# A change to a kernel

A Trainium2 kernel in Tile for eight cores. Each change is traced through the code before it is run; then its result is given, and at the end why.

## The inputs

From the reference program:

~~~python
kernel_name = 'mk_seq_postln_d1_jaxref_r4_5de41b'
~~~

The reference program's inputs, by name, type and shape, before any split over the cores:

~~~text
L0_attn_embedded: bfloat16 [8, 512, 256]
L0_attn_Wq: bfloat16 [256, 256]
L0_attn_bq: bfloat16 [256]
L0_attn_Wk: bfloat16 [256, 256]
L0_attn_bk: bfloat16 [256]
L0_attn_Wv: bfloat16 [256, 256]
L0_attn_bv: bfloat16 [256]
L0_attn_gamma: bfloat16 [256]
L0_attn_beta: bfloat16 [256]
L0_ffn_w1_w: bfloat16 [1024, 256]
L0_ffn_w1_s: bfloat16 [1024]
L0_ffn_w2_w: bfloat16 [1024, 256]
L0_ffn_w2_s: bfloat16 [1024]
L0_ffn_h1_w: bfloat16 [1024, 1024]
L0_ffn_h1_s: bfloat16 [1024]
L0_ffn_h2_w: bfloat16 [1024, 1024]
L0_ffn_h2_s: bfloat16 [1024]
L0_ffn_w3_w: bfloat16 [256, 1024]
L0_ffn_w3_s: bfloat16 [256]
~~~

## The kernel

This version passes the check below.

~~~python
import concourse.bass as bass
from concourse import mybir
from concourse.masks import make_identity
BF = mybir.dt.bfloat16
F32 = mybir.dt.float32
ACT = mybir.ActivationFunctionType
ALU = mybir.AluOpType
AX = mybir.AxisListType
def input_shard_spec():
    return {"L0_attn_embedded": (("core_a", "core_b", "hbm"), None, None)}
def kernel(tc, ins, outs):
    nc = tc.nc
    out = outs[0]
    x_d = ins["L0_attn_embedded"][0]
    SC = 1.0 / float(512.0 ** 0.5)
    EPS = 1e-5
    from contextlib import ExitStack
    with ExitStack() as es:
        cp = es.enter_context(tc.sbuf_pool(name="consts", bufs=1))
        wp = es.enter_context(tc.sbuf_pool(name="weights", bufs=1))
        ap_ = es.enter_context(tc.sbuf_pool(name="acts", bufs=1))
        pp = es.enter_context(tc.sbuf_pool(name="probs", bufs=4))
        tp = es.enter_context(tc.sbuf_pool(name="tmp", bufs=2))
        ps_s = es.enter_context(tc.psum_pool(name="ps_s", bufs=3))
        ps_t = es.enter_context(tc.psum_pool(name="ps_t", bufs=3))
        ps_a = es.enter_context(tc.psum_pool(name="ps_a", bufs=1))
        ps_m = es.enter_context(tc.psum_pool(name="ps_m", bufs=1))
        ET = mybir.EngineType
        es.enter_context(tc.manual_schedule(engines={ET.PE, ET.Activation, ET.DVE, ET.Pool, ET.SP}))
        wz = cp.tile([128, 512], BF, name="wz")
        nc.vector.memset(wz[:], 0.0)
        def warm(n=1):
            wm = ps_m.tile([128, 256], F32, name="mm")
            for _ in range(n):
                nc.tensor.matmul(wm[:], wz[:, 0:128], wz[:, 0:256], start=True, stop=True)
        warm(18)
        wqP = wp.tile([128, 2, 16, 32], BF, name="wqP")
        wkP = wp.tile([128, 2, 16, 32], BF, name="wkP")
        nc.gpsimd.memset(wqP[:], 0.0)
        nc.vector.memset(wkP[:], 0.0)
        def wload(name, d, rows, cols):
            t = wp.tile([128, cols // 128, rows], BF, name=name)
            nc.sync.dma_start_transpose(out=t[:], in_=d)
            return t
        xT = wload("xT", x_d, 512, 256)
        wqT = wload("wqT", ins["L0_attn_Wq"][:, :], 256, 256)
        wkT = wload("wkT", ins["L0_attn_Wk"][:, :], 256, 256)
        wvT = wload("wvT", ins["L0_attn_Wv"][:, :], 256, 256)
        w1T = wload("w1T", ins["L0_ffn_w1_w"][:, :], 1024, 256)
        w2T = wload("w2T", ins["L0_ffn_w2_w"][:, :], 1024, 256)
        h1T = wload("h1T", ins["L0_ffn_h1_w"][:, :], 1024, 1024)
        h2T = wload("h2T", ins["L0_ffn_h2_w"][:, :], 1024, 1024)
        w3T = wload("w3T", ins["L0_ffn_w3_w"][:, :], 256, 1024)
        brow = cp.tile([1, 2, 16, 32], BF, name="brow")
        nc.vector.memset(brow[:], 0.0)
        nc.vector.memset(brow[:, 1, :, 16:17], 1.0)
        nc.scalar.dma_start(out=brow[:, 0, :, 0:16], in_=ins["L0_attn_bq"][:].rearrange("(o h d) -> o h d", o=1, d=16))
        nc.scalar.dma_start(out=brow[:, 1, :, 0:16], in_=ins["L0_attn_bk"][:].rearrange("(o h d) -> o h d", o=1, d=16))
        bvb = cp.tile([128, 256], BF, name="bvb")
        nc.scalar.dma_start(out=bvb[:], in_=ins["L0_attn_bv"][:].partition_broadcast(128))
        x_sb = ap_.tile([128, 4, 256], BF, name="x_sb")
        scr = cp.tile([16, 128], BF, name="scr")
        s1r = cp.tile([128, 1024], BF, name="s1r")
        s2r = cp.tile([128, 1024], BF, name="s2r")
        gam = cp.tile([128, 256], BF, name="gam")
        bet = cp.tile([128, 256], BF, name="bet")
        w3s = cp.tile([128, 256], BF, name="w3s")
        ident = cp.tile([128, 128], BF, name="ident")
        make_identity(nc, ident[:])
        one1 = cp.tile([1, 1], BF, name="one1")
        nc.vector.memset(one1[:], 1.0)
        mps = [cp.tile([128, 4, 32], BF, name="mpad%d" % i) for i in range(4)]
        for m_ in mps:
            nc.vector.memset(m_[:], 0.0)
        vone = cp.tile([128, 32], BF, name="vone")
        nc.vector.memset(vone[:], 0.0)
        nc.vector.memset(vone[:, 16:17], 1.0)
        mhalf = cp.tile([128, 1], F32, name="mhalf")
        nc.vector.memset(mhalf[:], -0.5)
        def padw(P_, T_, eng):
            o, i = P_[:, :, :, 0:16], T_[:].rearrange("p a (h d) -> p a h d", d=16)
            if eng is nc.scalar:
                eng.copy(o, i)
            else:
                eng.tensor_copy(o, i)
        bps = ps_m.tile([128, 8], F32, name="mm")
        for j in range(2):
            for g in range(4):
                nc.tensor.matmul(bps[:, 4 * j + g:4 * j + g + 1],
                                 brow[:, j, 4 * g:4 * g + 4, :].rearrange("p h d -> p (h d)"), one1[:],
                                 start=True, stop=True)
        bcol = cp.tile([128, 8], F32, name="bcol")
        nc.vector.tensor_copy(bcol[:], bps[:])
        scol = cp.tile([128, 16], F32, name="scol")
        def mk_scol():
            sps = ps_m.tile([128, 16], BF, name="mm")
            nc.tensor.transpose(sps[:], scr[:], ident[0:16, 0:16])
            nc.vector.tensor_copy(scol[:], sps[:])
        qT = ap_.tile([128, 4, 512], BF, name="qT")
        kT = ap_.tile([128, 4, 512], BF, name="kT")
        qA = ap_.tile([128, 4, 512], BF, name="qA")
        vF = ap_.tile([128, 4, 16, 32], BF, name="vF")
        vZ = ap_.tile([128, 4, 16, 32], BF, name="vZ")
        nc.gpsimd.memset(vF[:], 0.0)
        nc.gpsimd.memset(vF[:, :, :, 16:17], 1.0)
        nc.gpsimd.memset(vZ[:], 0.0)
        nc.gpsimd.dma_start(out=x_sb[:], in_=x_d.rearrange("(t p) c -> p t c", p=128))
        nc.gpsimd.dma_start(out=s1r[:], in_=ins["L0_ffn_w1_s"][:].partition_broadcast(128))
        nc.gpsimd.dma_start(out=s2r[:], in_=ins["L0_ffn_w2_s"][:].partition_broadcast(128))
        for i, n in enumerate(["h1_s", "h2_s"]):
            nc.gpsimd.dma_start(out=scr[8 * i:8 * i + 8, :], in_=ins["L0_ffn_" + n][:].rearrange("(a b) -> a b", b=128))
        nc.gpsimd.dma_start(out=gam[:], in_=ins["L0_attn_gamma"][:].partition_broadcast(128))
        nc.gpsimd.dma_start(out=bet[:], in_=ins["L0_attn_beta"][:].partition_broadcast(128))
        nc.gpsimd.dma_start(out=w3s[:], in_=ins["L0_ffn_w3_s"][:].partition_broadcast(128))
        def proj_qk(dst, wP, j, g, pool, nm, eng):
            p = pool.tile([128, 512], F32, name=nm)
            for a in range(2):
                nc.tensor.matmul(p[:], wP[:, a, 4 * g:4 * g + 4, :].rearrange("p h d -> p (h d)"), xT[:, a, :],
                                 start=(a == 0), stop=(a == 1))
            bias = bcol[:, 4 * j + g:4 * j + g + 1]
            if eng is nc.scalar:
                nc.scalar.activation(dst[:, g, :], p[:], ACT.Identity, bias=bias)
            else:
                nc.vector.tensor_scalar(out=dst[:, g, :], in0=p[:], scalar1=bias, scalar2=None, op0=ALU.add)
        def proj_half(dst, wP, j, g, f):
            c = slice(256 * f, 256 * f + 256)
            p = ps_t.tile([128, 256], F32, name="st")
            for a in range(2):
                nc.tensor.matmul(p[:], wP[:, a, 4 * g:4 * g + 4, :].rearrange("p h d -> p (h d)"), xT[:, a, c],
                                 start=(a == 0), stop=(a == 1))
            nc.scalar.activation(dst[:, g, c], p[:], ACT.Identity, bias=bcol[:, 4 * j + g:4 * j + g + 1])
        def proj_v(kt):
            p = ps_t.tile([128, 256], F32, name="st")
            for a in range(2):
                nc.tensor.matmul(p[:], xT[:, a, kt * 128:(kt + 1) * 128], wvT[:, a, :], start=(a == 0), stop=(a == 1))
            vr = tp.tile([128, 256], BF, name="vr")
            nc.scalar.copy(vr[:], p[:])
            h = lambda t: t.rearrange("p (h d) -> p h d", d=16)
            nc.gpsimd.tensor_tensor(out=vZ[:, kt, :, 0:16], in0=h(vr[:]), in1=h(bvb[:]), op=ALU.add)
            nc.gpsimd.tensor_copy(vF[:, kt, :, 0:16], vZ[:, kt, :, 0:16])
        def s_head(u, hh):
            g, qt = divmod(u, 4)
            r = slice(32 * hh, 32 * hh + 32)
            s = ps_s.tile([128, 512], F32, name="s")
            nc.tensor.matmul(s[:], qT[r, g, qt * 128:(qt + 1) * 128], kT[r, g, :], start=True, stop=True)
            nc.vector.tensor_reduce(out=mps[u % 4][:, hh, 16:17], in_=s[:], axis=AX.X, op=ALU.max, negate=True)
        def q_part(u):
            g, qt = divmod(u, 4)
            c = slice(qt * 128, qt * 128 + 128)
            p = ps_m.tile([128, 128], F32, name="mm")
            nc.tensor.matmul(p[:], mps[u % 4][:].rearrange("p h d -> p (h d)"), ident[:], start=True, stop=False)
            nc.tensor.matmul(p[:], ident[:], qT[:, g, c], start=False, stop=True)
            nc.scalar.copy(qA[:, g, c], p[:])
        avs = [None] * 4
        Ps = {}
        def t_head(u, hh):
            g, qt = divmod(u, 4)
            c = slice(qt * 128, qt * 128 + 128)
            if hh == 0:
                Ps[u] = pp.tile([128, 4, 4, 128], BF, name="P")
            r = slice(32 * hh, 32 * hh + 32)
            st = ps_t.tile([128, 4, 128], F32, name="st")
            for kt in range(4):
                nc.tensor.matmul(st[:, kt, :], kT[r, g, kt * 128:(kt + 1) * 128], qA[r, g, c], start=True, stop=True)
            nc.scalar.activation(Ps[u][:, hh], st[:], ACT.Exp, scale=SC)
        def quad(si, u, hs):
            tiles = []
            for i in si:
                uu, hh = divmod(i, 4)
                g, qt = divmod(uu, 4)
                r = slice(32 * hh, 32 * hh + 32)
                s_ = ps_s.tile([128, 512], F32, name="s")
                nc.tensor.matmul(s_[:], qT[r, g, qt * 128:(qt + 1) * 128], kT[r, g, :], start=True, stop=True)
                tiles.append((uu, hh, s_))
            if hs:
                g, qt = divmod(u, 4)
                c = slice(qt * 128, qt * 128 + 128)
                if hs[0] == 0:
                    Ps[u] = pp.tile([128, 4, 4, 128], BF, name="P")
                sts = [ps_t.tile([128, 4, 128], F32, name="st") for _ in hs]
                for kt in range(4):
                    for hh, st in zip(hs, sts):
                        r = slice(32 * hh, 32 * hh + 32)
                        nc.tensor.matmul(st[:, kt, :], kT[r, g, kt * 128:(kt + 1) * 128], qA[r, g, c], start=True, stop=True)
                for hh, st in zip(hs, sts):
                    nc.scalar.activation(Ps[u][:, hh], st[:], ACT.Exp, scale=SC)
            for uu, hh, s_ in tiles:
                nc.vector.tensor_reduce(out=mps[uu % 4][:, hh, 16:17], in_=s_[:], axis=AX.X, op=ALU.max, negate=True)
        Pms = {}
        def mask(u):
            g, qt = divmod(u, 4)
            Pms[u] = pp.tile([128, 4, 128], BF, name="Pm")
            nc.gpsimd.affine_select(out=Pms[u][:], in_=Ps[u][:, :, qt, :], pattern=[[0, 4], [-1, 128]],
                                    compare_op=ALU.is_ge, fill=0.0, base=0, channel_multiplier=1)
        def av_part(u):
            g, qt = divmod(u, 4)
            if qt == 0:
                avs[g] = ps_a.tile([128, 512], F32, name="av")
            av = avs[g]
            c = slice(qt * 128, qt * 128 + 128)
            P, Pm = Ps.pop(u), Pms.pop(u)
            mms = [(kt, "F" if kt > qt else "1", False) for kt in range(4)] + [(qt, "Z", True)]
            for n, (kt, w, masked) in enumerate(mms):
                for hh in range(4):
                    r = slice(32 * hh, 32 * hh + 32)
                    W = vone[:] if w == "1" else (vF if w == "F" else vZ)[:, kt, 4 * g + hh, :]
                    nc.tensor.matmul(av[r, c], W, Pm[:, hh, :] if masked else P[:, hh, kt, :],
                                     start=(n == 0), stop=(n == 4), skip_group_check=True)
        x1 = ap_.tile([128, 4, 256], BF, name="x1")
        x1T = ap_.tile([128, 2, 512], BF, name="x1T")
        xb = ap_.tile([128, 4, 256], F32, name="xb")
        def stats(src):
            st6 = tp.tile([128, 6], F32, name="st6")
            mv = tp.tile([128, 2], F32, name="mv")
            rs = tp.tile([128, 1], F32, name="rs")
            nc.vector.bn_stats(st6[:], src)
            nc.vector.bn_aggr(mv[:], st6[:])
            nc.vector.tensor_scalar(out=rs[:], in0=mv[:, 1:2], scalar1=EPS, scalar2=None, op0=ALU.add)
            nc.gpsimd.tensor_tensor(out=rs[:], in0=rs[:], in1=mhalf[:], op=ALU.pow)
            return mv, rs
        def z_steps(g):
            fast = g > 0
            T = {}
            def tr():
                T["zt"] = tp.tile([128, 16, 32], F32, name="zt")
                nc.vector.transpose(out=T["zt"][:], in_=avs[g][:].rearrange("p (t j) -> p j t", j=16))
            def rec():
                T["rd"] = tp.tile([128, 16, 1], F32, name="rd")
                nc.vector.reciprocal(T["rd"][:], T["zt"][:, :, 16:17])
            eng = nc.vector if fast else nc.gpsimd
            def mul():
                T["y"] = tp.tile([128, 16, 16], F32, name="y")
                eng.tensor_tensor(out=T["y"][:], in0=T["zt"][:, :, 0:16], in1=T["rd"][:].to_broadcast([128, 16, 16]), op=ALU.mult)
                T["yf"] = T["y"][:].rearrange("p j d -> p (j d)")
            def add():
                eng.tensor_tensor(out=T["yf"], in0=T["yf"], in1=x_sb[:, g, :], op=ALU.add)
            def mkstats(key, nm):
                def bn():
                    T["st6"] = tp.tile([128, 6], F32, name="st6")
                    nc.vector.bn_stats(T["st6"][:], T[key])
                def agg():
                    T["mv"] = tp.tile([128, 2], F32, name="mv")
                    nc.vector.bn_aggr(T["mv"][:], T["st6"][:])
                def rs():
                    T["rs"] = tp.tile([128, 1], F32, name="rs")
                    nc.vector.tensor_scalar(out=T["rs"][:], in0=T["mv"][:, 1:2], scalar1=EPS, scalar2=None, op0=ALU.add)
                    nc.gpsimd.tensor_tensor(out=T["rs"][:], in0=T["rs"][:], in1=mhalf[:], op=ALU.pow)
                def nmr():
                    T["nm"] = tp.tile([128, 1], F32, name="nm")
                    nc.vector.scalar_tensor_tensor(out=T["nm"][:], in0=T["mv"][:, 0:1], scalar=-1.0, in1=T["rs"][:],
                                                   op0=ALU.mult, op1=ALU.mult)
                return [bn, agg, rs] + ([nmr] if nm else [])
            def yn():
                T["yn"] = tp.tile([128, 256], F32, name="yn")
                T["ynf"] = T["yn"][:]
            def n1f():
                yn()
                nc.vector.scalar_tensor_tensor(out=T["ynf"], in0=T["yf"], scalar=T["mv"][:, 0:1], in1=gam[:],
                                               op0=ALU.subtract, op1=ALU.mult)
            def n2f():
                nc.vector.scalar_tensor_tensor(out=T["ynf"], in0=T["ynf"], scalar=T["rs"][:], in1=xb[:, g, :],
                                               op0=ALU.mult, op1=ALU.add)
            def n3f():
                nc.vector.tensor_scalar(out=x1[:, g, :], in0=T["ynf"], scalar1=T["mv"][:, 0:1], scalar2=T["rs"][:],
                                        op0=ALU.subtract, op1=ALU.mult)
            def n1s():
                yn()
                nc.scalar.activation(T["ynf"], T["yf"], ACT.Identity, bias=T["nm"][:], scale=T["rs"][:])
            def n2s():
                nc.gpsimd.tensor_tensor(out=T["ynf"], in0=T["ynf"], in1=gam[:], op=ALU.mult)
                nc.gpsimd.tensor_tensor(out=T["ynf"], in0=T["ynf"], in1=xb[:, g, :], op=ALU.add)
            def n3s():
                nc.scalar.activation(x1[:, g, :], T["ynf"], ACT.Identity, bias=T["nm"][:], scale=T["rs"][:])
            def pt():
                T["p"] = ps_m.tile([128, 2, 128], BF, name="mm")
                for a in range(2):
                    nc.tensor.transpose(T["p"][:, a, :], x1[:, g, a * 128:(a + 1) * 128], ident[:])
            def cp_():
                nc.scalar.copy(x1T[:, :, g * 128:(g + 1) * 128], T["p"][:])
            def nop():
                pass
            N = [nop]
            if fast:
                return ([tr, rec, mul, add] + mkstats("yf", False) + N + [n1f, n2f] + mkstats("ynf", False) + N * 2
                        + [n3f] + N * 3 + [pt, cp_])
            return ([tr, rec, mul, add] + N * 2 + mkstats("yf", True)[:3] + N + mkstats("yf", True)[3:] + N + [n1s, n2s] + N * 2
                    + mkstats("ynf", True)[:3] + N + mkstats("ynf", True)[3:] + N + [n3s] + N + [pt, cp_])
        hA = ap_.tile([128, 8, 512], BF, name="hA")
        hB = ap_.tile([128, 8, 512], BF, name="hB")
        mine = ap_.tile([128, 4, 256], BF, name="mine")
        w1S = wp.tile([128, 2, 1024], BF, name="w1S")
        w2S = wp.tile([128, 2, 1024], BF, name="w2S")
        def l1(tk, ots, pool, nm):
            w = tk.stop - tk.start
            n = len(ots)
            T = {}
            def mm():
                T["ab"] = pool.tile([128, 2, n, w], F32, name=nm)
                for j, W in enumerate((w1S, w2S)):
                    for i, ot in enumerate(ots):
                        for a in range(2):
                            nc.tensor.matmul(T["ab"][:, j, i, :], W[:, a, ot * 128:ot * 128 + 128], x1T[:, a, tk],
                                             start=(a == 0), stop=(a == 1))
            def act():
                T["t"] = tp.tile([128, n, w], F32, name="si", bufs=3)
                nc.scalar.activation(T["t"][:], T["ab"][:, 0], ACT.Tanh, scale=0.5)
            def dve():
                T["u"] = tp.tile([128, n, w], F32, name="su", bufs=3)
                nc.vector.scalar_tensor_tensor(out=T["u"][:], in0=T["t"][:], scalar=1.0, in1=T["ab"][:, 0],
                                               op0=ALU.add, op1=ALU.mult)
            def pool_():
                nc.vector.scalar_tensor_tensor(out=hA[:, ots[0]:ots[0] + n, tk], in0=T["ab"][:, 1], scalar=0.5, in1=T["u"][:],
                                               op0=ALU.mult, op1=ALU.mult)
            return [mm, act, dve, pool_]
        def l1e(tk, ots, pool, nm):
            n, w = len(ots), tk.stop - tk.start
            T = {}
            def mm():
                T["ab"] = pool.tile([128, 2, n, w], F32, name=nm)
                for j, W in enumerate((w1S, w2S)):
                    for i, ot in enumerate(ots):
                        for a in range(2):
                            nc.tensor.matmul(T["ab"][:, j, i, :], W[:, a, ot * 128:ot * 128 + 128], x1T[:, a, tk],
                                             start=(a == 0), stop=(a == 1))
            def ev():
                T["c"] = tp.tile([128, 2, n, w], BF, name="eab", bufs=2)
                nc.scalar.copy(T["c"][:], T["ab"][:])
            def act():
                T["t"] = tp.tile([128, n, w], BF, name="et", bufs=2)
                nc.scalar.activation(T["t"][:], T["c"][:, 0], ACT.Tanh, scale=0.5)
            def pool_():
                T["u"] = tp.tile([128, n, w], BF, name="eu", bufs=2)
                nc.gpsimd.tensor_scalar(out=T["u"][:], in0=T["t"][:], scalar1=0.5, scalar2=0.5, op0=ALU.mult, op1=ALU.add)
                nc.gpsimd.tensor_tensor(out=T["u"][:], in0=T["u"][:], in1=T["c"][:, 0], op=ALU.mult)
            def dve():
                nc.vector.tensor_tensor(out=hA[:, ots[0]:ots[0] + n, tk], in0=T["c"][:, 1], in1=T["u"][:], op=ALU.mult)
            return [mm, ev, act, pool_, dve]
        def hid(f, src, W, dst, so, o2):
            tk = slice(f * 256, f * 256 + 256)
            p = ps_t.tile([128, 2, 256], F32, name="st")
            for i in range(2):
                ot = 2 * o2 + i
                for k in range(8):
                    nc.tensor.matmul(p[:, i, :], W[:, k, ot * 128:ot * 128 + 128], src[:, k, tk], start=(k == 0), stop=(k == 7))
            for i in range(2):
                ot = 2 * o2 + i
                nc.scalar.activation(dst[:, ot, tk], p[:, i, :], ACT.Gelu, scale=scol[:, so + ot:so + ot + 1])
        hP = ap_.tile([128, 8, 256], BF, name="hP")
        def hid_pre(g, q):
            p = ps_s.tile([128, 2, 128], F32, name="s") if g == 0 else ps_t.tile([128, 2, 128], F32, name="st")
            for i in range(2):
                for k in range(8):
                    nc.tensor.matmul(p[:, i, :], h1T[:, k, (2 * q + i) * 128:(2 * q + i) * 128 + 128],
                                     hA[:, k, 128 * g:128 * g + 128], start=(k == 0), stop=(k == 7))
            (nc.scalar.copy if g == 0 else nc.vector.tensor_copy)(hP[:, 2 * q:2 * q + 2, 128 * g:128 * g + 128], p[:])
        def hid_g(g, q, pool, nm):
            tk = slice(128 * g, 128 * g + 128)
            p = pool.tile([128, 2, 128], F32, name=nm)
            for i in range(2):
                for k in range(8):
                    nc.tensor.matmul(p[:, i, :], h2T[:, k, (2 * q + i) * 128:(2 * q + i) * 128 + 128],
                                     hB[:, k, tk], start=(k == 0), stop=(k == 7))
            for i in range(2):
                ot = 2 * q + i
                nc.scalar.activation(hA[:, ot, tk], p[:, i, :], ACT.Gelu, scale=scol[:, 8 + ot:9 + ot])
        def gelu_pre(q):
            for ot in (2 * q, 2 * q + 1):
                nc.scalar.activation(hB[:, ot, 0:256], hP[:, ot, :], ACT.Gelu, scale=scol[:, ot:ot + 1])
        w3S = wp.tile([128, 8, 256], BF, name="w3S")
        def w3_mm(o, g, ks):
            if ks[0] == 0:
                nc.tensor.matmul(o[:], ident[:], x1[:, g, :], start=True, stop=False)
            for k in ks:
                nc.tensor.matmul(o[:], hA[:, k, g * 128:g * 128 + 128], w3S[:, k, :], start=False, stop=(k == 7))
        def w3_fin(os_, gs):
            st6 = [tp.tile([128, 6], F32, name="st6") for _ in gs]
            mv = [tp.tile([128, 2], F32, name="mv") for _ in gs]
            rs = [tp.tile([128, 1], F32, name="rs") for _ in gs]
            R = range(len(gs))
            for i in R:
                nc.vector.bn_stats(st6[i][:], os_[i][:])
            for i in R:
                nc.vector.bn_aggr(mv[i][:], st6[i][:])
            for i in R:
                nc.vector.tensor_scalar(out=rs[i][:], in0=mv[i][:, 1:2], scalar1=EPS, scalar2=None, op0=ALU.add)
            for i in R:
                nc.gpsimd.tensor_tensor(out=rs[i][:], in0=rs[i][:], in1=mhalf[:], op=ALU.pow)
            for i in R:
                nc.vector.tensor_scalar(out=mine[:, gs[i], :], in0=os_[i][:], scalar1=mv[i][:, 0:1], scalar2=rs[i][:],
                                        op0=ALU.subtract, op1=ALU.mult)
        every = ap_.tile([128, 8, 4, 256], BF, name="every")
        def send(g0, n):
            dst = every[:, :, g0:g0 + n, :]
            with tc.collective(replica_groups=[list(range(8))], shared_outs=[dst], sems=1) as cc:
                (recv,) = cc.sems
                cc.remote_dma_broadcast_einops(dst.rearrange("p r t c -> p r (t c)"),
                                               mine[:, g0:g0 + n, :].rearrange("p t c -> p (t c)"),
                                               remote_sem=recv, repeat="R p f -> S p R f")
                cc.wait_inc(recv, 16, acquire=[dst])
            for g in range(g0, g0 + n):
                nc.sync.dma_start(out=out[:, 128 * g:128 * g + 128, :].rearrange("r p c -> p r c"), in_=every[:, :, g, :])
        padw(wqP, wqT, nc.vector)
        padw(wkP, wkT, nc.vector)
        proj_qk(qT, wqP, 0, 0, ps_s, "s", nc.scalar)
        p0 = ps_t.tile([128, 512], F32, name="st")
        for a in range(2):
            nc.tensor.matmul(p0[:], wkP[:, a, 0:4, :].rearrange("p h d -> p (h d)"), xT[:, a, :], start=(a == 0), stop=(a == 1))
        nc.vector.tensor_scalar(out=kT[:, 0, 0:256], in0=p0[:, 0:256], scalar1=bcol[:, 4:5], scalar2=None, op0=ALU.add)
        nc.scalar.activation(kT[:, 0, 256:512], p0[:, 256:512], ACT.Identity, bias=bcol[:, 4:5])
        for hh in range(4):
            s_head(0, hh)
        proj_v(0)
        for hh in range(4):
            s_head(1, hh)
            if hh == 1:
                q_part(0)
                proj_v(1)
        s_head(2, 0)
        s_head(2, 1)
        later = [[] for _ in range(64 + 40)]
        for i, kt in ((0, 2), (2, 3)):
            later[i].append(lambda kt=kt: proj_v(kt))
        for i, g, d in ((1, 1, 1), (10, 2, 3), (24, 3, 3)):
            for n in range(4):
                dst, wP, j, f = (kT, wkP, 1, n) if n < 2 else (qT, wqP, 0, n - 2)
                later[i + d * n].append(lambda dst=dst, wP=wP, j=j, g=g, f=f: proj_half(dst, wP, j, g, f))
        later[22].append(mk_scol)
        for q in range(16):
            j, a, hf = q // 8, (q // 4) % 2, q % 4
            later[8 + 2 * q].append(lambda j=j, a=a, c=slice(256 * hf, 256 * hf + 256): nc.gpsimd.tensor_tensor(
                out=(w1S, w2S)[j][:, a, c], in0=(w1T, w2T)[j][:, a, c], in1=(s1r, s2r)[j][:, c], op=ALU.mult))
        for g in range(4):
            later[12 * g].append(lambda g=g: nc.gpsimd.tensor_tensor(
                out=xb[:, g, :], in0=x_sb[:, g, :], in1=bet[:], op=ALU.add))
        def fold3(k):
            nc.gpsimd.tensor_tensor(out=w3S[:, k, :], in0=w3T[:, k, :], in1=w3s[:], op=ALU.mult)
        E0, H0, E1 = (44, 46, 48, 50), (55, 57, 59, 61), (56, 58, 60, 62)
        zend = []
        for g in range(4):
            base = 16 * g + 18
            st = z_steps(g)
            while (base + len(st) - 2) % 4 != 2:
                st.insert(-2, lambda: None)
            for i, f in enumerate(st):
                later[base + i].append(f)
            zend.append(base + i)
        for p, s0 in enumerate(E0):
            for d, f in zip((0, 0, 1, 2, 4), l1e(slice(0, 128), [2 * p, 2 * p + 1], ps_s, "s")):
                later[s0 + d].append(f)
        for p, s0 in enumerate(H0):
            later[s0].append(lambda p=p: hid_pre(0, p))
        for p, s0 in enumerate(E1):
            for i, f in enumerate(l1(slice(128, 256), [2 * p, 2 * p + 1], ps_s, "s")):
                later[s0 + i].append(f)
        last = 72
        assert len(later) > max(zend)
        WARM = (0, 0)
        for u in range(18):
            for d in range(2):
                i0 = 4 * u + 2 * d + 10
                if WARM[0] <= u < WARM[1]:
                    warm(2)
                quad([i for i in (i0, i0 + 1) if i < 64], u, [2 * d, 2 * d + 1] if u < 16 else [])
                if d == 0 and u + 1 < 16:
                    q_part(u + 1)
                if d == 1 and u < 16:
                    mask(u)
                if d == 1 and 1 <= u <= 16:
                    av_part(u - 1)
                for f in later[4 * u + 2 * d] + later[4 * u + 2 * d + 1]:
                    f()
        for l in later[72:last]:
            for f in l:
                f()
        fl = [f for l in later[max(last, 72):] for f in l]
        def nxt(n):
            for _ in range(n):
                if fl:
                    fl.pop(0)()
        def l1g(g, p, pool=ps_s, nm="s"):
            for f in l1(slice(128 * g, 128 * g + 128), [2 * p, 2 * p + 1], pool, nm):
                f()
        for q in range(4):
            hid_pre(1, q)
            gelu_pre(q)
            nxt((4, 3, len(fl) - 2, 0)[q])
        for p in range(4):
            l1g(2, p, *((ps_s, "s") if p < 3 else (ps_t, "st")))
        nxt(99)
        for k in range(8):
            fold3(k)
        for o2 in range(4):
            hid(0, hB, h2T, hA, 8, o2)
            l1g(3, o2)
        def w3_all(g):
            o = ps_s.tile([128, 256], F32, name="s")
            w3_mm(o, g, range(8))
            w3_fin([o], [g])
            send(g, 1)
        w3_all(0)
        for o2 in range(4):
            hid(1, hA, h1T, hB, 0, o2)
        w3_all(1)
        for q in range(4):
            hid_g(2, q, ps_t, "st")
        hid_g(3, 0, ps_t, "st")
        w3_all(2)
        for q in range(1, 4):
            hid_g(3, q, ps_t, "st")
        w3_all(3)
~~~

## The check

Each version is built for the chip and then run in the instruction-level simulator with its race detector on. The run must end, and the outputs must be finite and agree with the reference within bounds. A version can fail by a data race, a semaphore race, a deadlock, NaN or inf, wrong values, a read of memory that it has not written, or a refusal by the build. The simulator fills memory that was never written with NaN and refuses most reads of bytes that still belong to an earlier tile. Tile gives a tile its slot at its first write; tiles of one tag take their slots in the order in which the code first writes them, while other ready work may be reordered; a deadlock over slots is found when the kernel is built.

## Change 1, to the kernel above

~~~diff
--- before.py
+++ after.py
@@ -177,7 +177,8 @@
                 c = slice(qt * 128, qt * 128 + 128)
                 if hs[0] == 0:
                     Ps[u] = pp.tile([128, 4, 4, 128], BF, name="P")
-                sts = [ps_t.tile([128, 4, 128], F32, name="st") for _ in hs]
+                late = not si and hs[0] == 2
+                sts = [(ps_s if late else ps_t).tile([128, 4, 128], F32, name="s" if late else "st") for _ in hs]
                 for kt in range(4):
                     for hh, st in zip(hs, sts):
                         r = slice(32 * hh, 32 * hh + 32)
@@ -347,12 +348,12 @@
                 nc.scalar.activation(dst[:, ot, tk], p[:, i, :], ACT.Gelu, scale=scol[:, so + ot:so + ot + 1])
         hP = ap_.tile([128, 8, 256], BF, name="hP")
         def hid_pre(g, q):
-            p = ps_s.tile([128, 2, 128], F32, name="s") if g == 0 else ps_t.tile([128, 2, 128], F32, name="st")
+            p = ps_t.tile([128, 2, 128], F32, name="st")
             for i in range(2):
                 for k in range(8):
                     nc.tensor.matmul(p[:, i, :], h1T[:, k, (2 * q + i) * 128:(2 * q + i) * 128 + 128],
                                      hA[:, k, 128 * g:128 * g + 128], start=(k == 0), stop=(k == 7))
-            (nc.scalar.copy if g == 0 else nc.vector.tensor_copy)(hP[:, 2 * q:2 * q + 2, 128 * g:128 * g + 128], p[:])
+            nc.vector.tensor_copy(hP[:, 2 * q:2 * q + 2, 128 * g:128 * g + 128], p[:])
         def hid_g(g, q, pool, nm):
             tk = slice(128 * g, 128 * g + 128)
             p = pool.tile([128, 2, 128], F32, name=nm)
@@ -434,7 +435,7 @@
                 out=xb[:, g, :], in0=x_sb[:, g, :], in1=bet[:], op=ALU.add))
         def fold3(k):
             nc.gpsimd.tensor_tensor(out=w3S[:, k, :], in0=w3T[:, k, :], in1=w3s[:], op=ALU.mult)
-        E0, H0, E1 = (44, 46, 48, 50), (55, 57, 59, 61), (56, 58, 60, 62)
+        E0, H0, E1 = (44, 46, 48, 50), (56, 58, 60, 62), (57, 59, 61, 63)
         zend = []
         for g in range(4):
             base = 16 * g + 18
@@ -451,7 +452,7 @@
             later[s0].append(lambda p=p: hid_pre(0, p))
         for p, s0 in enumerate(E1):
             for i, f in enumerate(l1(slice(128, 256), [2 * p, 2 * p + 1], ps_s, "s")):
-                later[s0 + i].append(f)
+                later[s0].append(f)
         last = 72
         assert len(later) > max(zend)
         WARM = (0, 0)
~~~

### Trace

1. The diff, hunk by hunk:
- `quad`: `late = not si and hs[0] == 2`. The two score tiles of a late call come from `ps_s` tag "s" instead of `ps_t` tag "st". Shape stays [128, 4, 128] F32, 2048 bytes per partition.
- `hid_pre`: group 0 moves from `ps_s` to `ps_t`, and its evacuation from `nc.scalar.copy` to `nc.vector.tensor_copy`.
- `H0` becomes 56, 58, 60, 62 and `E1` becomes 57, 59, 61, 63.
- The `E1` loop appends all four functions of `l1` at `s0`, not at `s0 + i`.

2. When is `late` true? In the main loop `i0 = 4 * u + 2 * d + 10`. At u=13, d=0, `i0` is 62, so `si` is [62, 63]. At u=13, d=1, it is 64, so `si` is empty and `hs` is [2, 3]: late. At u=14 and u=15, d=0 has `hs[0]` 0 and d=1 is late. At u=16, 17 `hs` is empty; does `hs[0]` then raise? The line sits under `if hs:`, so it is not reached. First trip u=0, d=0: `si` is [10, 11], not late.

3. Capacity: bufs are 3 + 3 + 1 + 1 = 8 banks. Tag "s" already holds [128, 512] F32, the same 2 KiB. No bank is added, and each tile fits one bank.

4. Could two row tiles write one bank together? `r` is 64:96 and 96:128 for hh = 2, 3, and the `kt` loop alternates between them. The Trainium skill's PSUM page warns of collisions between row tiles sharing a bank. Here `sts` holds two distinct tiles, simultaneously live, hence two banks. Reuse of a bank follows its previous reader. No collision.

5. Slots of "s", in code order from (13,0): two score tiles, read by `tensor_reduce` at the end of that `quad`; (13,1): two late tiles, read by both `activation(..., ACT.Exp)` calls before `quad` returns; (14,0): one `ab` from later[57]; (14,1): two late plus one `ab`; (15,0): one `ab`; (15,1): two late plus one `ab`. Does any tile keep a reader placed after a request that needs its slot? At most two tiles are open at once, with three slots. `ab` is read by `act`, `dve` and `pool_`, which now all follow `mm` within the same `later` entry. The last E0 tile, from later[50], is evacuated by `ev` at entry 50. Every wait therefore points backward in code order, which the scheduled queues follow, so no cycle arises.

6. Slots of "st": (14,0) opens two score tiles, whose Exps are issued in `quad`; then later[56] opens one `hid_pre` tile, read by `tensor_copy` straight after its matmuls. (14,1) uses only the `hid_pre` tile, since its scores are in `ps_s`. (15,0) and (15,1) repeat this. Again every reader precedes the fourth request. Closed.

7. Does `hid_pre(0, 0)` at 56 read complete `hA[:, k, 0:128]`? Its writers are the `l1e` `dve` steps at `s0 + 4`: 48, 50, 52, 54. All eight k tiles are written before 56. h1T has one unchanged load. Closed.

8. Does E1 at 57 read `x1T[:, a, 128:256]` after its write? For g=1, `base` is 34 and the fast list has 21 steps; 34 + 19 = 53 leaves remainder 1, so one filler makes 22. `pt` lands at 54, `cp_` at 55. The last `w1S`/`w2S` fold is at 8 + 30 = 38. Both precede 57.

9. Does collapsing the four steps break a value? The list order is `mm, act, dve, pool_`: `T["ab"]`, then `T["t"]`, then `T["u"]`, then `hA`. Each key exists when used. "si" and "su" have three buffers and each tile is consumed inside its own entry. The loop variable `i` is merely unused; `f` is appended by value.

10. Is the vector copy legal? VectorE may read F32 PSUM, and BF output goes to SBUF `hP`. `hP` columns 0:128 are all written by entry 62; `hid_pre(1, q)` fills 128:256 before `gelu_pre(q)` reads 0:256. Accumulation in `p` runs i=0 to its stop before i=1 starts, so no open group loses its bits. E1 writes `hA` columns 128:256, disjoint from the 0:128 that `hid_pre(0)` reads, and finishes at 63, before `hid_pre(1)` after the loop.

11. The highest new entry is 63, inside the 72 drained by the loop; the later `fl` list is untouched. No collective or semaphore line changes. The riskiest new access is the late pair in `ps_s` interleaved with E1 tiles; it closes at the Exp loop within `quad` and at `pool_` within the same entry. No fault was found: the forecast is that the version passes.

Verdict before the run: it passes the check (chance of passing: 94 in 100).

### Result

The version passed the check.

## Why change 1 passed

A near version deadlocked:

~~~text
concourse.bass_interp.DeadlockException: Deadlock detected!
Tile s_1550 (needed by I-1552, InstMatmult from kernel.py::185) is waiting for a slot of tag 's' (without tag= or offset=, a tile's tag is its name) of pool 'ps_s' (bufs=3); all of that tag's slots are held by s_1491, s_1540, s_1549.
If the tiles on a line above must be live at the same time, raise bufs= for their tag or give some of them another tag.
Core 0, ins I-1553, InstMatmult from kernel.py::185 deadlocked waiting for instruction I-1552, InstMatmult from kernel.py::185 to start in instruction I-1553
[cut]
~~~

From that version to this one:

~~~diff
--- before.py
+++ after.py
@@ -453,5 +453,5 @@
         for p, s0 in enumerate(E1):
             for i, f in enumerate(l1(slice(128, 256), [2 * p, 2 * p + 1], ps_s, "s")):
-                later[s0 + i].append(f)
+                later[s0].append(f)
         last = 72
         assert len(later) > max(zend)
~~~

The likeliest place to break is tag "s", `bufs=3`, at u=15, d=1. There `late` is true, so `quad` opens two "s" tiles whose matmuls alternate in the `kt` loop; both must be live. `later[s0].append(f)` runs `mm, act, dve, pool_` within one entry, so in code order every E1 `ab` has its last reader before the next "s" request. At most two slots are then needed.

The near version has `later[s0 + i].append(f)`. The `ab` made at 59 is last read at 62, and the one made at 61 at 64. Entries 62 and 63 run after the `quad` of u=15, d=1, so that call needs two `ab` plus two late tiles: four live, three slots. The message agrees: `s_1550` waits while `s_1491`, `s_1540`, `s_1549` hold the slots; these are likely the two `ab` tiles and the first late tile.

The slot cannot free. In entry 62, `hid_pre(0, 3)` was appended before the `pool_` step; its `nc.vector.tensor_copy` needs matmuls queued on TensorE behind the blocked one, and `pool_` is queued behind that copy on VectorE. At u=14, d=1 only one `ab` was open, and three fit. The rule comes from the message (slots per tag); the count comes from the code.

The trace in hindsight. The forecast was right, for the right reason. Step 5 decided it: it counts the "s" slots trip by trip and rests on `act`, `dve` and `pool_` following `mm` in the same entry. The near run confirms that this is what matters. Step 5 also relies on the queues following code order, for which the printed support is `manual_schedule`. The pass settles its slot doubt and that of step 6 for the build; it settles nothing about bank collisions on the chip, which step 4 argues separately from two distinct live tiles.

To carry over. When tiles of another stage are moved to a shared PSUM tag, count the tiles live at each request in code order, including those whose last reader sits in a later entry, and check whether that reader is queued behind work that needs the blocked engine.
